# A change to a kernel

A Trainium2 kernel in Tile for eight cores. Each change is traced through the code before it is run; then its result is given, and at the end why.

## The inputs

From the reference program:

~~~python
kernel_name = 'mk_macaron_d1_jaxref_r8_0d8d45'
~~~

The reference program's inputs, by name, type and shape, before any split over the cores:

~~~text
L0_attn_x: bfloat16 [2, 1024, 128]
L0_attn_Wq: bfloat16 [128, 128]
L0_attn_Wk: bfloat16 [128, 128]
L0_attn_Wv: bfloat16 [128, 128]
L0_ffn_Wqkv: bfloat16 [6, 128, 3072]
L0_ffn_q_scale: bfloat16 [6, 64]
L0_ffn_k_scale: bfloat16 [6, 64]
L0_ffn_Wo: bfloat16 [6, 1024, 128]
L0_ffn_ln_g: bfloat16 [6, 128]
L0_ffn_ln_b: bfloat16 [6, 128]
L0_ffn_W1: bfloat16 [6, 128, 682]
L0_ffn_b1: bfloat16 [6, 682]
L0_ffn_W2: bfloat16 [6, 341, 128]
L0_ffn_b2: bfloat16 [6, 128]
~~~

## The kernel

This version passes the check below.

~~~python
import contextlib
import numpy as np
from concourse import bass, mybir
from concourse.kernels.custom_comms.mesh import tile_mesh_allgather_device
BF = mybir.dt.bfloat16
F32 = mybir.dt.float32
I32 = mybir.dt.int32
ACT = mybir.ActivationFunctionType
ALU = mybir.AluOpType
NOSYNC = mybir.DependencyInfo(mybir.DependencyClass.NoSync, mybir.DependencyReason.DATA)
NL = 6
C = 128
HX = 36
XW = HX + 2 * C
HK = 32
NH = 16
DI = 341
NEG = -30000.0
GROUPS = [list(range(8))]
A, B = 0, 1
def input_shard_spec():
    return {}
def _host_tables():
    half = np.arange(0, 64, 2, dtype=np.float64)
    inv_freq = 1.0 / 10000.0 ** (half / 64)
    base = (half + 0.4 * 64) / (1.4 * 64)
    t = np.arange(HK + 2 * C, dtype=np.float64)
    ang = inv_freq[:, None] * t[None, :]
    zeta = base[:, None] ** ((t[None, :] - 144.0) / 16.0)
    c, s = np.cos(ang), np.sin(ang)
    tabs = [c * zeta, s * zeta, c / zeta, s / zeta]
    return np.concatenate([np.tile(a, (4, 1))[:, None, :] for a in tabs], axis=1)
def _host_masks():
    j = np.arange(C)[:, None]
    a = np.arange(C)[None, :]
    own = np.where((a - j >= 0) & (a - j <= 32), 0.0, NEG)
    a32 = np.arange(32)[None, :]
    blk = np.where(a32 <= np.arange(32)[:, None], 0.0, NEG)
    mb = np.full((C, 160), NEG)
    mb[:, :C] = own
    mb[96:, C:] = blk
    ma = np.full((4, C, 4, 160), NEG)
    ma[:, :, :, :C] = own[None, :, None, :]
    for first in range(1, 4):
        for g in range(4):
            ma[first, 32 * g : 32 * g + 32, g, C:] = blk
    return mb, ma
def kernel(tc, ins, outs):
    nc = tc.nc
    out = outs[0]
    PS = bass.MemoryType.PSUM
    x_flat = ins["L0_attn_x"][:, :, :].rearrange("b n d -> (b n) d")
    def inline(name, arr, dt=F32):
        return nc.inline_tensor(np.ascontiguousarray(arr.astype(mybir.dt.np(dt))), name=name)
    n2_np = np.zeros((128, 4, 128))
    rb_np = np.zeros((128, 4, 128))
    for g in range(4):
        for h in range(4):
            n2_np[32 * h : 32 * h + 32, g, 32 * g + 8 * h : 32 * g + 8 * h + 8] = 1.0
            rb_np[32 * g + 8 * h, g, 32 * h : 32 * h + 32] = 1.0
    sel_np = np.zeros((128, NL, 162))
    for l in range(NL):
        sel_np[l, l, :] = 1.0
        sel_np[32 + l, l, :] = 1.0
    cparts = [np.concatenate([np.eye(128), np.full((128, 128), 1.0 / 128)], axis=1), np.eye(128) - 1.0 / 128, n2_np.reshape(128, 512), rb_np.reshape(128, 512), sel_np.reshape(128, NL * 162)]
    cpack_np = np.concatenate(cparts, axis=1)
    offs = np.cumsum([0] + [p.shape[1] for p in cparts])
    mask_b, mask_a = _host_masks()
    cpack_d = inline("cpack", cpack_np, BF)
    tabs_d = inline("rot_tabs", _host_tables())
    maskb_d = inline("mask_b", np.repeat(mask_b[:, None, :], 2, axis=1), BF)
    maska_d = inline("mask_a", mask_a, BF)
    flag_d = inline("flag_tab", np.repeat(np.array([0.0, 1.0, 1.0, 1.0])[:, None, None], 128, axis=1))
    pid = nc.partition_id()
    vpid = nc.vector.partition_id()
    mm = nc.tensor.matmul
    tt = nc.vector.tensor_tensor
    ts = nc.vector.tensor_scalar
    with contextlib.ExitStack() as st:
        const = st.enter_context(tc.tile_pool(name="const", bufs=1))
        wpool = st.enter_context(tc.tile_pool(name="weights", bufs=1))
        stg = st.enter_context(tc.tile_pool(name="stage", bufs=1))
        res = st.enter_context(tc.tile_pool(name="res", bufs=2))
        wk = st.enter_context(tc.tile_pool(name="work", bufs=1))
        wk2 = st.enter_context(tc.tile_pool(name="work2", bufs=2))
        wkg = st.enter_context(tc.tile_pool(name="workg", bufs=4))
        wkr = st.enter_context(tc.tile_pool(name="workr", bufs=8))
        wkq = st.enter_context(tc.tile_pool(name="workq", bufs=10))
        ps_a = st.enter_context(tc.tile_pool(name="ps_a", bufs=2, space=PS))
        ps_s = st.enter_context(tc.tile_pool(name="ps_s", bufs=1, space=PS))
        sbank = [ps_s.tile([128, 3, 160], F32, name=f"sb{h}") for h in range(4)]
        def keep_warm(prev, bank):
            i = mm(sbank[bank][:, :, :], lhsT=ident, rhs=cpack[:, 0:480], start=True, stop=True)
            after(i, prev)
            after(i, state["bank"][bank])
            state["bank"][bank] = i
            return i
        def psum(shape, name, dt=F32, tag="a"):
            return ps_a.tile(shape, dt, name=name, tag=tag)
        state = {"exp_after": None, "exp_insts": [], "slot": 0, "bank": [None] * 4}
        def after(inst, prev):
            if prev is not None:
                tc.add_manual_dep(inst.ins, prev.ins.name, NOSYNC, reason="activation table order")
        def act_exp(*a, **k):
            i = nc.scalar.activation(*a, **k)
            after(i, state["exp_after"])
            state["exp_insts"].append(i)
            return i
        state["exp_after"] = nc.scalar.preload_act_table_set("natural_log_exp_and_others")
        x_tok = const.tile([128, 3, 128], BF, name="x_tok")
        halo_start = ((pid + 7) % 8) * 256 + (256 - HX)
        nc.sync.dma_start(out=x_tok[:, 0:2, :], in_=x_flat[bass.ds(pid * 256, 256), :].rearrange("(a p) d -> p a d", p=128))
        nc.sync.dma_start(out=x_tok[0:HX, 2, :], in_=x_flat[bass.ds(halo_start, HX), :])
        cpack = const.tile([128, cpack_np.shape[1]], BF, name="cpack_b")
        nc.scalar.dma_start(out=cpack[:], in_=cpack_d[:, :])
        ident = cpack[:, 0:128]
        onesm = cpack[:, 128:256]
        cmat = cpack[:, offs[1] : offs[2]]
        n2sel = cpack[:, offs[2] : offs[3]].rearrange("p (g c) -> p g c", g=4)
        rbsel = cpack[:, offs[3] : offs[4]].rearrange("p (g c) -> p g c", g=4)
        sel = cpack[:, offs[4] : offs[5]].rearrange("p (l c) -> p l c", l=NL)
        flag = const.tile([128, 1], F32, name="flag")
        nc.scalar.dma_start(out=flag[:], in_=flag_d[bass.ds(pid % 4, 1), :, :].rearrange("o p s -> (o p) s"))
        wqk, wv, wo, w1, w2, raw = [], [], [], [], [], [None] * NL
        for l in range(NL):
            wqk.append(wpool.tile([128, 2, 4, 2, 128], BF, name=f"wqk{l}"))
            wv.append(wpool.tile([128, 1024], BF, name=f"wv{l}"))
            wo.append(wpool.tile([128, 8, 128], BF, name=f"wo{l}"))
            w1.append(wpool.tile([128, 2, 384], BF, name=f"w1_{l}"))
            w2.append(wpool.tile([128, 3, 128], BF, name=f"w2_{l}"))
        def load_weights(l):
            raw[l] = stg.tile([128, 2048], BF, name="wqk_raw")
            nc.sync.dma_start(out=raw[l][:], in_=ins["L0_ffn_Wqkv"][l, :, 0:2048])
            nc.sync.dma_start(out=wv[l][:], in_=ins["L0_ffn_Wqkv"][l, :, 2048:3072])
            nc.sync.dma_start(out=wo[l][:], in_=ins["L0_ffn_Wo"][l, :, :].rearrange("(c p) d -> p c d", p=128))
            nc.gpsimd.memset(w1[l][:, :, DI:384], 0.0)
            nc.sync.dma_start(out=w1[l][:, :, 0:DI], in_=ins["L0_ffn_W1"][l, :, :].rearrange("p (a f) -> p a f", a=2))
            nc.gpsimd.memset(w2[l][64:128, 2, :], 0.0)
            nc.sync.dma_start(out=w2[l][:, 0:2, :], in_=ins["L0_ffn_W2"][l, 0:256, :].rearrange("(c p) d -> p c d", p=128))
            nc.sync.dma_start(out=w2[l][0:85, 2, :], in_=ins["L0_ffn_W2"][l, 256:341, :])
        def prep_wqk(l, eng):
            for i in range(2):
                for g in range(4):
                    c = i * 1024 + g * 256
                    eng.tensor_copy(
                        wqk[l][:, i, g, :, :].rearrange("p s (h d) -> p s h d", h=4),
                        raw[l][:, c : c + 256].rearrange("p (h s d) -> p s h d", h=4, s=2),
                    )
        load_weights(0)
        tabs_f = wk.tile([128, 4, HK + 2 * C], F32, name="tabs_f", tag="big")
        nc.scalar.dma_start(out=tabs_f[:], in_=tabs_d[:, :, :])
        maskb = const.tile([128, 2, 160], BF, name="maskb")
        nc.scalar.dma_start(out=maskb[:], in_=maskb_d[:, :, :])
        maska = const.tile([128, 4, 160], BF, name="maska")
        nc.scalar.dma_start(out=maska[:], in_=maska_d[bass.ds(pid % 4, 1), :, :, :].rearrange("o p s q -> (o p) s q"))
        prow = const.tile([18, 128], BF, name="prow")
        qrow = const.tile([24, 128], BF, name="qrow")
        for i, nm in enumerate(["L0_ffn_b2", "L0_ffn_ln_g", "L0_ffn_ln_b"]):
            nc.gpsimd.dma_start(out=prow[6 * i : 6 * i + 6, :], in_=ins[nm][:, :])
        for i, nm in enumerate(["L0_ffn_q_scale", "L0_ffn_k_scale"]):
            for hf in range(2):
                r = (i * 2 + hf) * 6
                nc.gpsimd.dma_start(out=qrow[r : r + 6, 0:32], in_=ins[nm][:, hf * 32 : hf * 32 + 32])
        b1all = const.tile([128, 2, 384], BF, name="b1all")
        nc.gpsimd.memset(b1all[:], 0.0)
        nc.gpsimd.dma_start(out=b1all[0:NL, :, 0:DI], in_=ins["L0_ffn_b1"][:, :].rearrange("l (a f) -> l a f", a=2))
        vt = [[const.tile([128, NH, 65], BF, name=f"vt{c}{k}") for k in range(2)] for c in range(2)]
        vhs = [const.tile([128, 4, 65], BF, name=f"vh{k}") for k in range(2)]
        xzb = [const.tile([128, 640], BF, name=f"xz{k}") for k in range(2)]
        for k in range(2):
            nc.gpsimd.memset(xzb[k][:], 0.0)
        pbuf = [const.tile([128, 4, 4, 256], BF, name=f"pb{c}") for c in range(2)]
        epst = const.tile([128, 1], F32, name="epst")
        nc.vector.memset(epst[:], 1e-5)
        for c in range(2):
            for k in range(2):
                nc.gpsimd.memset(vt[c][k][:, :, 64:65], 1.0)
            nc.gpsimd.memset(vhs[c][:, :, 64:65], 1.0)
            nc.gpsimd.memset(pbuf[c][:, :, :, 160:256], 0.0)
        lnk = const.tile([128, 1], F32, name="lnk")
        nc.vector.memset(lnk[:], float(10.0 * np.log(2.0)))
        blnsel = const.tile([128, NL, 128], BF, name="blnsel")
        nc.gpsimd.memset(blnsel[:], 0.0)
        rs_all = const.tile([128, 2 * NL * 2, NH], F32, name="rs_all")
        for rep in range(1, 4):
            nc.vector.tensor_copy(qrow[:, rep * 32 : rep * 32 + 32], qrow[:, 0:32])
        pp = psum([128, 128], "pt", BF)
        nc.tensor.transpose(pp[:, 0:18], prow[:, :], ident[0:18, 0:18])
        nc.tensor.transpose(pp[:, 64:88], qrow[:, :], ident[0:24, 0:24])
        pcol = const.tile([128, 128], F32, name="pcol")
        nc.vector.tensor_copy(pcol[:, 0:18], pp[:, 0:18])
        nc.vector.tensor_copy(pcol[:, 64:88], pp[:, 64:88])
        for l in range(NL):
            nc.vector.tensor_copy(blnsel[:, l, 32 + l : 33 + l], pcol[:, 12 + l : 13 + l])
        nqs = const.tile([128, 24], F32, name="nqs")
        ts(nqs[:], pcol[:, 64:88], -1.0, None, op0=ALU.mult)
        def prep_bias(l):
            for part in range(2):
                pb = psum([128, 384], "pb")
                mm(pb[:], lhsT=blnsel[:, l, :], rhs=w1[l][:, part, :], start=True, stop=True)
                tt(b1all[32:64, part, :], b1all[32:64, part, :], pb[32:64, :], op=ALU.add)
        tabs = [None] * NL
        def prep_tab(l, eng):
            tb = const.tile([128, 2, 2, 2, HK + 2 * C], BF, name=f"tab{l}")
            for i in range(2):
                qa = pcol[:, 64 + (2 * i) * 6 + l : 65 + (2 * i) * 6 + l]
                qb = pcol[:, 64 + (2 * i + 1) * 6 + l : 65 + (2 * i + 1) * 6 + l]
                nqb = nqs[:, (2 * i + 1) * 6 + l : (2 * i + 1) * 6 + l + 1]
                cs, sn = tabs_f[:, 2 * i, :], tabs_f[:, 2 * i + 1, :]
                eng.tensor_scalar(tb[:, 0, i, 0, :], cs, qa, None, op0=ALU.mult)
                eng.tensor_scalar(tb[:, 0, i, 1, :], cs, qb, None, op0=ALU.mult)
                eng.tensor_scalar(tb[:, 1, i, 0, :], sn, qa, None, op0=ALU.mult)
                eng.tensor_scalar(tb[:, 1, i, 1, :], sn, nqb, None, op0=ALU.mult)
            tabs[l] = tb
        def layer_norm(src, n):
            xc = psum([128, n], "xc")
            i = mm(xc[:], lhsT=cmat, rhs=src, start=True, stop=True)
            keep_warm(i, 0)
            keep_warm(i, 1)
            sq = wk.tile([128, XW], BF, name="lnsq")
            nc.scalar.activation(sq[:, 0:n], xc[:], ACT.Square)
            var = psum([128, n], "var")
            i = mm(var[:], lhsT=onesm, rhs=sq[:, 0:n], start=True, stop=True)
            keep_warm(i, 2)
            keep_warm(i, 3)
            keep_warm(i, 0)
            y = wk.tile([128, XW], F32, name="rstd")
            act_exp(y[:, 0:n], var[:], ACT.Ln, bias=epst[:, 0:1])
            act_exp(y[:, 0:n], y[:, 0:n], ACT.Exp, scale=-0.5)
            return xc, y
        def shift_cols(x, c0, n, name):
            xs = wk2.tile([128, n], BF, name=name)
            nc.gpsimd.tensor_copy(xs[0:64, :], x[0:64, c0 : c0 + n])
            nc.vector.tensor_copy(xs[64:128, :], x[64:128, c0 - 1 : c0 + n - 1])
            return xs
        def project(c, l, par, xs):
            o = HK if c == A else 0
            own = xs[:, o : o + C]
            t0 = HK + c * C
            tb = tabs[l]
            n2 = psum([128, 2, C], "n2")
            pr = []
            for g in range(4):
                pt = psum([128, 2, 2, C], "proj", tag="p")
                for i in range(2):
                    for s in range(2):
                        mm(pt[:, i, s, :], lhsT=wqk[l][:, i, g, s, :], rhs=own, start=True, stop=True)
                qk = wkg.tile([128, 2, 2, C], BF, name="qk")
                nc.scalar.copy(qk[:], pt[:])
                sq = wk2.tile([128, 2, 2, C], BF, name="sq")
                tt(sq[:], qk[:], qk[:], op=ALU.mult)
                for s in range(2):
                    i = mm(n2[:], lhsT=n2sel[:, g, :], rhs=sq[:, :, s, :], start=(g == 0 and s == 0), stop=(g == 3 and s == 1))
                keep_warm(i, g)
                p = wk2.tile([128, 2, 4, C], BF, name="rot")
                qkm = qk[:].rearrange("p i s t -> p (i s) t")
                tt(
                    p[:],
                    qkm.unsqueeze(1).broadcast_to([128, 2, 4, C]),
                    tb[:, :, :, :, t0 : t0 + C].rearrange("p j i s t -> p j (i s) t"),
                    op=ALU.mult,
                )
                pa = wkr.tile([128, 2, 2, C], BF, name="rota")
                p1 = p[:, 0, :, :].rearrange("p (i s) t -> p i s t", i=2)
                p2 = p[:, 1, :, :].rearrange("p (i s) t -> p i s t", i=2)
                nc.gpsimd.tensor_tensor(pa[:], p1, p2[:, :, ::-1, :], op=ALU.add)
                pr.append(pa)
            lnt = wk.tile([128, 2 * C + HK], F32, name=f"lnt{c}")
            ts(lnt[:, 0 : 2 * C], n2[:].rearrange("p i t -> p (i t)"), 1e-24, None, op0=ALU.max)
            pah = None
            if c == A:
                ph = psum([128, 4, 2, HK], "projh", tag="p")
                for g in range(4):
                    for s in range(2):
                        mm(ph[:, g, s, :], lhsT=wqk[l][:, 1, g, s, :], rhs=xs[:, 0:HK], start=True, stop=True)
                kh = wk.tile([128, 4, 2, HK], BF, name="kh")
                nc.scalar.copy(kh[:], ph[:])
                sqh = wk.tile([128, 4, 2, HK], BF, name="sqh")
                tt(sqh[:], kh[:], kh[:], op=ALU.mult)
                n2h = psum([128, HK], "n2h")
                for g in range(4):
                    for s in range(2):
                        mm(n2h[:], lhsT=n2sel[:, g, :], rhs=sqh[:, g, s, :], start=(g == 0 and s == 0), stop=(g == 3 and s == 1))
                ts(lnt[:, 2 * C : 2 * C + HK], n2h[:], 1e-24, None, op0=ALU.max)
                pph = [wk.tile([128, 4, 2, HK], BF, name=f"roth{j}") for j in range(2)]
                for j in range(2):
                    tt(pph[j][:], kh[:], tb[:, j, 1, :, 0:HK].unsqueeze(1).broadcast_to([128, 4, 2, HK]), op=ALU.mult)
                pah = wk.tile([128, 4, 2, HK], BF, name="rotha")
                tt(pah[:], pph[0][:], pph[1][:, :, ::-1, :], op=ALU.add)
                xz = xzb[par]
                nc.gpsimd.tensor_copy(xz[:].rearrange("p (g c) -> p g c", c=160)[:, :, 0:HK], xs[:, 0:HK].unsqueeze(1).broadcast_to([128, 4, HK]))
                pv = psum([128, 4, 64], "vhps", tag="p")
                for g in range(4):
                    mm(pv[:], lhsT=xz[:, g * C : g * C + C], rhs=wv[l][:, g * 256 : g * 256 + 256], start=(g == 0), stop=(g == 3))
                nc.scalar.copy(vhs[par][:, :, 0:64], pv[:])
            for hf in range(2):
                pv = psum([128, 8, 64], "vps", tag="p")
                mm(pv[:], lhsT=own, rhs=wv[l][:, hf * 512 : hf * 512 + 512], start=True, stop=True)
                nc.scalar.copy(vt[c][par][:, hf * 8 : hf * 8 + 8, 0:64], pv[:])
            return pr, pah, lnt
        def normalize(c, pr, pah, lnt):
            w = 2 * C + (HK if c == A else 0)
            rb = wk.tile([128, 2 * C + HK], BF, name=f"rb{c}")
            act_exp(lnt[:, 0:w], lnt[:, 0:w], ACT.Ln, scale=float(2.0**20))
            act_exp(rb[:, 0:w], lnt[:, 0:w], ACT.Exp, scale=-0.5, bias=lnk[:, 0:1])
            qf = []
            for g in range(4):
                rp = psum([128, 2, C], "rp")
                mm(rp[:], lhsT=rbsel[:, g, :], rhs=rb[:, 0 : 2 * C], start=True, stop=True)
                rps = wkg.tile([128, 2, C], BF, name="rps")
                nc.scalar.copy(rps[:], rp[:])
                f = wkq.tile([128, 2, 2, C], BF, name="qf")
                tt(f[:], pr[g][:], rps[:].unsqueeze(2).broadcast_to([128, 2, 2, C]), op=ALU.mult)
                qf.append(f)
            kfh = None
            if c == A:
                rph = psum([128, 4, HK], "rph")
                for g in range(4):
                    mm(rph[:, g, :], lhsT=rbsel[:, g, :], rhs=rb[:, 2 * C : w], start=True, stop=True)
                kfh = wk2.tile([128, 2, 4, HK], BF, name="kfh")
                tt(kfh[:], pah[:].rearrange("p g s t -> p s g t"), rph[:].unsqueeze(1).broadcast_to([128, 2, 4, HK]), op=ALU.mult)
            return qf, kfh
        def attend(c, l, par, idx, qf, kfh, qfa):
            pb = pbuf[c]
            aT = []
            def scores(g):
                z = state["slot"] % 3
                state["slot"] += 1
                msk = maska[:, g, :] if c == A else maskb[:, 0, :]
                for h in range(4):
                    i = mm(sbank[h][:, z, :], lhsT=ident, rhs=msk, start=True, stop=False)
                    after(i, state["bank"][h])
                first = True
                for s in range(2):
                    for h in range(4):
                        r = slice(32 * h, 32 * h + 32)
                        lw = kfh[r, s, :, :].rearrange("p g t -> p (g t)") if c == A else qfa[g][r, 1, s, :]
                        k = mm(
                            sbank[h][:, z, C:160],
                            lhsT=lw,
                            rhs=qf[g][r, 0, s, 0:32],
                            start=False,
                            stop=False,
                            tile_position=(32 * h, 0),
                        )
                        after(k, i)
                for s in range(2):
                    for h in range(4):
                        r = slice(32 * h, 32 * h + 32)
                        state["bank"][h] = mm(
                            sbank[h][:, z, 0:C],
                            lhsT=qf[g][r, 1, s, :],
                            rhs=qf[g][r, 0, s, :],
                            start=False,
                            stop=(s == 1),
                            tile_position=(32 * h, 0),
                        )
                        after(state["bank"][h], k)
                for h in range(4):
                    act_exp(pb[:, h, g, 0:160], sbank[h][:, z, :], ACT.Exp, scale=8.0)
            def values(g):
                o = psum([128, 4, 65], "o")
                for h in range(4):
                    pvv = vhs[par][:, h, :] if c == A else vt[A][par][:, 4 * g + h, :]
                    mm(o[:, h, :], lhsT=pb[:, h, g, 0:C], rhs=vt[c][par][:, 4 * g + h, :], start=True, stop=False)
                    mm(o[:, h, :], lhsT=pb[:, h, g, C:256], rhs=pvv, start=False, stop=True)
                rs = rs_all[:, idx, 4 * g : 4 * g + 4]
                nc.vector.reciprocal(rs.unsqueeze(2), o[:, :, 64:65])
                on = wkg.tile([128, 4, 64], BF, name="on")
                tt(on[:], o[:, :, 0:64], rs.unsqueeze(2).broadcast_to([128, 4, 64]), op=ALU.mult)
                tp = psum([128, 2, C], "aT", BF, tag="p")
                for q in range(2):
                    nc.tensor.transpose(tp[:, q, :], on[:, 2 * q : 2 * q + 2, :].rearrange("p a d -> p (a d)"), ident)
                a = wkg.tile([128, 2, C], BF, name="aTs")
                nc.scalar.copy(a[:], tp[:])
                aT.append(a)
            for g in range(4):
                scores(g)
                if g > 0:
                    values(g - 1)
            values(3)
            yo = psum([128, C], "yo")
            for p in range(8):
                mm(yo[:], lhsT=wo[l][:, p, :], rhs=aT[p // 2][:, p % 2, :], start=(p == 0), stop=(p == 7))
            return yo
        def ffn_norm(l, x1):
            n = XW - 2
            xs = shift_cols(x1, 2, n, "xf")
            xc, y = layer_norm(xs[:], n)
            xn = wk.tile([128, n], BF, name="xn")
            nc.vector.scalar_tensor_tensor(xn[:], xc[:], pcol[:, 6 + l : 7 + l], y[:, 0:n], op0=ALU.mult, op1=ALU.mult)
            return xn
        def ffn(c, l, x1, x2, xn, gelu_after):
            a, e = (0, 162) if c == A else (162, 290)
            n = e - a
            pg = psum([128, 3, n], "pg", tag="p")
            pa = psum([128, 3, n], "pa", tag="p")
            for part, t in ((1, pg), (0, pa)):
                for j in range(3):
                    mm(t[:, j, :], lhsT=b1all[:, part, j * 128 : j * 128 + 128], rhs=sel[:, l, 0:n], start=True, stop=False)
                    mm(t[:, j, :], lhsT=w1[l][:, part, j * 128 : j * 128 + 128], rhs=xn[:, a:e], start=False, stop=True)
            gl = wk.tile([128, 3, n], BF, name=f"gl{c}")
            gi = nc.scalar.activation(gl[:], pg[:], ACT.Gelu)
            after(gi, gelu_after)
            ht = wk.tile([128, 3, n], BF, name=f"ht{c}")
            tt(ht[:], pa[:], gl[:], op=ALU.mult)
            y2 = psum([128, n], "y2")
            for j in range(3):
                i = mm(y2[:], lhsT=w2[l][:, j, :], rhs=ht[:, j, :], start=(j == 0), stop=(j == 2))
            keep_warm(i, 1 + c)
            nc.vector.scalar_tensor_tensor(x2[:, 2 + a : 2 + e], y2[:], pcol[:, l : l + 1], x1[:, 2 + a : 2 + e], op0=ALU.add, op1=ALU.add)
            if c == A:
                ts(x2[:, 2:HX], x2[:, 2:HX], flag[:, 0:1], None, op0=ALU.mult)
            return gi
        def halo_exchange(src, dst):
            ev = wk.tile([128, 8, HX], F32, name="halo_all")
            with tc.collective(replica_groups=GROUPS, shared_outs=[ev[:]], sems=1) as cc:
                inc = cc.remote_dma_broadcast_einops(ev[:], src, remote_sem=cc.sems[0], repeat="R p f -> S p R f")
                cc.wait_inc(cc.sems[0], inc, acquire=[ev[:]])
            ts(dst, ev[:, bass.ds((vpid + 7) % 8, 1), :].rearrange("p o f -> p (o f)"), flag[:, 0:1], None, op0=ALU.mult)
        def layer(l, stage, x):
            par = l % 2
            xsa = shift_cols(x, HX - HK, HK + C, "xsa")
            xsb = shift_cols(x, HX + C, C, "xsb")
            pja = project(A, l, par, xsa)
            pjb = project(B, l, par, xsb)
            qfa, kfh = normalize(A, *pja)
            qfb, _ = normalize(B, *pjb)
            idx = (stage * NL + l) * 2
            x1 = res.tile([128, XW], F32, name="x1")
            yb = attend(B, l, par, idx + 1, qfb, None, qfa)
            tt(x1[:, HX + C :], x[:, HX + C :], yb[:], op=ALU.add)
            halo_exchange(x1[:, XW - HX :], x1[:, 0:HX])
            ya = attend(A, l, par, idx, qfa, kfh, None)
            tt(x1[:, HX : HX + C], x[:, HX : HX + C], ya[:], op=ALU.add)
            xn = ffn_norm(l, x1)
            gp = nc.scalar.preload_act_table_set("gelu_and_others")
            for i in state["exp_insts"]:
                after(gp, i)
            state["exp_insts"] = []
            x2 = res.tile([128, XW], F32, name="x2")
            g1 = ffn(A, l, x1, x2, xn, gp)
            g2 = ffn(B, l, x1, x2, xn, gp)
            ep = nc.scalar.preload_act_table_set("natural_log_exp_and_others")
            after(ep, g1)
            after(ep, g2)
            state["exp_after"] = ep
            return x2
        xt = const.tile([128, HX + 2 * C], BF, name="xt")
        for j, (o, n) in enumerate([(HX, 128), (HX + 128, 128), (0, HX)]):
            tp = psum([128, 128], "tp", BF)
            nc.tensor.transpose(tp[:, 0:n], x_tok[0:n, j, :], ident[0:n, 0:n])
            nc.vector.tensor_copy(xt[:, o : o + n], tp[:, 0:n])
        x = res.tile([128, XW], F32, name="x2")
        xc, y = layer_norm(xt[:], XW)
        tt(x[:], xc[:], y[:], op=ALU.mult)
        ts(x[:, 0:HX], x[:, 0:HX], flag[:, 0:1], None, op0=ALU.mult)
        prep_wqk(0, nc.vector)
        prep_tab(0, nc.vector)
        prep_bias(0)
        for l in range(NL):
            if l + 1 < NL:
                load_weights(l + 1)
            x = layer(l, 0, x)
            if l + 1 < NL:
                prep_wqk(l + 1, nc.gpsimd)
                prep_tab(l + 1, nc.gpsimd)
                prep_bias(l + 1)
        x1f = const.tile([128, 2 * C], F32, name="x1f")
        nc.vector.scalar_tensor_tensor(x1f[:], x[:, HX:], 0.5, xt[:, HX:], op0=ALU.mult, op1=ALU.add)
        wat0 = const.tile([128, 3, 128], BF, name="wat")
        for i, nm in enumerate(["L0_attn_Wq", "L0_attn_Wk", "L0_attn_Wv"]):
            nc.gpsimd.dma_start(out=wat0[:, i, :], in_=ins[nm][:, :])
        wtp = psum([128, 3, 128], "wtp", BF)
        for i in range(3):
            nc.tensor.transpose(wtp[:, i, :], wat0[:, i, :], ident)
        wat = const.tile([128, 3, 128], BF, name="watT")
        nc.vector.tensor_copy(wat[:], wtp[:])
        xb1 = const.tile([128, 2 * C], BF, name="xb1")
        nc.vector.tensor_copy(xb1[:], x1f[:])
        mine = const.tile([128, 2 * C], BF, name="mine")
        xc, y = layer_norm(xb1[:], 2 * C)
        tt(mine[:], xc[:], y[:, 0 : 2 * C], op=ALU.mult)
        every = wk.tile([128, 8, 2 * C], BF, name="every", tag="ev")
        tile_mesh_allgather_device(tc, every[:], mine[:], "R p f -> S p R f", replica_groups=GROUPS)
        gb = [pbuf[c][:].rearrange("p h g q -> p (h g q)").rearrange("p (n q) -> p n q", n=4) for c in range(2)]
        gslot = [gb[0][:, 0, :], gb[0][:, 1, :], gb[0][:, 2, :], gb[1][:, 0, :], gb[0][:, 3, :], gb[1][:, 1, :], gb[1][:, 2, :]]
        nc.vector.tensor_copy(gslot[6].rearrange("p (r f) -> p r f", r=4), every[:, bass.ds(vpid & 4, 4), :])
        kfl = gslot[6]
        kT = gslot[0]
        for hf in range(2):
            pk = psum([128, 512], "pk")
            mm(pk[:], lhsT=wat[:, 1, :], rhs=kfl[:, hf * 512 : (hf + 1) * 512], start=True, stop=True)
            nc.scalar.copy(kT[:, hf * 512 : (hf + 1) * 512], pk[:])
        qT = const.tile([128, 2 * C], BF, name="qT")
        pq = psum([128, 2 * C], "pq")
        mm(pq[:], lhsT=wat[:, 0, :], rhs=mine[:], start=True, stop=True)
        nc.vector.tensor_copy(qT[:], pq[:])
        vg = gslot[1].rearrange("p (a b) -> p a b", a=8)
        for hf in range(2):
            pv = psum([128, 512], "pvg")
            for j in range(4):
                mm(pv[:, j * 128 : (j + 1) * 128], lhsT=kfl[:, (hf * 4 + j) * 128 : (hf * 4 + j + 1) * 128], rhs=wat[:, 2, :], start=True, stop=True)
            nc.scalar.copy(vg[:, hf * 4 : hf * 4 + 4, :].rearrange("p a b -> p (a b)"), pv[:])
        og = [None, None]
        for t in range(2):
            sl, mx = [], const.tile([128, 4], F32, name=f"mx{t}")
            for hf in range(2):
                sg = psum([128, 512], "sg")
                mm(sg[:], lhsT=qT[:, t * 128 : (t + 1) * 128], rhs=kT[:, hf * 512 : (hf + 1) * 512], start=True, stop=True)
                nc.vector.tensor_reduce(mx[:, hf : hf + 1], sg[:], axis=mybir.AxisListType.X, op=ALU.max)
                sl.append(sg)
            tt(mx[:, 2:3], mx[:, 0:1], mx[:, 1:2], op=ALU.max)
            ts(mx[:, 2:3], mx[:, 2:3], -1.0, None, op0=ALU.mult)
            pg = gslot[2 + t]
            sm = const.tile([128, 4], F32, name=f"sm{t}")
            for hf in range(2):
                act_exp(pg[:, hf * 512 : (hf + 1) * 512], sl[hf][:], ACT.Exp, bias=mx[:, 2:3], accum_out=sm[:, hf : hf + 1])
            tt(sm[:, 2:3], sm[:, 0:1], sm[:, 1:2], op=ALU.add)
            nc.vector.reciprocal(sm[:, 3:4], sm[:, 2:3])
            ts(pg, pg, sm[:, 3:4], float(1.0 / np.sqrt(128.0)), op0=ALU.mult, op1=ALU.mult)
            ptb = gslot[4 + t].rearrange("p (a b) -> p a b", a=8)
            for hf in range(2):
                tp = psum([128, 512], "tpg", BF)
                for j in range(4):
                    nc.tensor.transpose(tp[:, j * 128 : (j + 1) * 128], pg[:, (hf * 4 + j) * 128 : (hf * 4 + j + 1) * 128], ident)
                nc.vector.tensor_copy(ptb[:, hf * 4 : hf * 4 + 4, :].rearrange("p a b -> p (a b)"), tp[:])
            og[t] = psum([128, C], "og")
            for j in range(8):
                mm(og[t][:], lhsT=vg[:, j, :], rhs=ptb[:, j, :], start=(j == 0), stop=(j == 7))
        x2f = const.tile([128, 2 * C], F32, name="x2f")
        x2fb = const.tile([128, 2 * C], BF, name="x2fb")
        for t in range(2):
            tt(x2f[:, t * C : t * C + C], x1f[:, t * C : t * C + C], og[t][:], op=ALU.add)
            nc.vector.tensor_copy(x2fb[:, t * C : t * C + C], x2f[:, t * C : t * C + C])
        for c in range(2):
            nc.gpsimd.memset(pbuf[c][:, :, :, 160:256], 0.0)
        x = res.tile([128, XW], F32, name="x2")
        xc, y = layer_norm(x2fb[:], 2 * C)
        tt(x[:, HX:], xc[:], y[:, 0 : 2 * C], op=ALU.mult)
        halo_exchange(x[:, XW - HX :], x[:, 0:HX])
        for l in range(NL):
            x = layer(l, 1, x)
        fin = const.tile([128, 2 * C], BF, name="fin")
        nc.vector.scalar_tensor_tensor(fin[:], x[:, HX:], 0.5, x2f[:], op0=ALU.mult, op1=ALU.add)
        fo = psum([128, 2, 128], "fo", BF)
        for t in range(2):
            nc.tensor.transpose(fo[:, t, :], fin[:, t * 128 : (t + 1) * 128], ident)
        fot = const.tile([128, 2, 128], BF, name="fot")
        nc.vector.tensor_copy(fot[:], fo[:])
        every3 = wk.tile([128, 8, 256], BF, name="every3", tag="ev")
        tile_mesh_allgather_device(tc, every3[:], fot[:].rearrange("p a d -> p (a d)"), "R p f -> S p R f", replica_groups=GROUPS)
        ofl = out[:, :, :].rearrange("b n d -> (b n) d").rearrange("(r a p) d -> p r a d", r=8, a=2)
        e3 = every3[:].rearrange("p r (a d) -> p r a d", a=2)
        for r in range(8):
            eng = nc.sync if r % 2 == 0 else nc.scalar
            eng.dma_start(out=ofl[:, r], in_=e3[:, r])
~~~

## The check

Each version is built for the chip and then run in the instruction-level simulator with its race detector on. The run must end, and the outputs must be finite and agree with the reference within bounds. A version can fail by a data race, a semaphore race, a deadlock, NaN or inf, wrong values, a read of memory that it has not written, or a refusal by the build. The simulator fills memory that was never written with NaN and refuses most reads of bytes that still belong to an earlier tile. Tile gives a tile its slot at its first write; tiles of one tag take their slots in the order in which the code first writes them, while other ready work may be reordered; a deadlock over slots is found when the kernel is built.

## Change 1, to the kernel above

~~~diff
--- before.py
+++ after.py
@@ -36,14 +36,13 @@
     own = np.where((a - j >= 0) & (a - j <= 32), 0.0, NEG)
     a32 = np.arange(32)[None, :]
     blk = np.where(a32 <= np.arange(32)[:, None], 0.0, NEG)
-    mb = np.full((C, 160), NEG)
-    mb[:, :C] = own
-    mb[96:, C:] = blk
-    ma = np.full((4, C, 4, 160), NEG)
+    ma = np.full((5, C, 4, 160), NEG)
     ma[:, :, :, :C] = own[None, :, None, :]
-    for first in range(1, 4):
+    for first in range(1, 5):
         for g in range(4):
             ma[first, 32 * g : 32 * g + 32, g, C:] = blk
+    mb = ma[4]
+    ma = ma[:4]
     return mb, ma
 def kernel(tc, ins, outs):
     nc = tc.nc
@@ -68,7 +67,7 @@
     mask_b, mask_a = _host_masks()
     cpack_d = inline("cpack", cpack_np, BF)
     tabs_d = inline("rot_tabs", _host_tables())
-    maskb_d = inline("mask_b", np.repeat(mask_b[:, None, :], 2, axis=1), BF)
+    maskb_d = inline("mask_b", mask_b, BF)
     maska_d = inline("mask_a", mask_a, BF)
     flag_d = inline("flag_tab", np.repeat(np.array([0.0, 1.0, 1.0, 1.0])[:, None, None], 128, axis=1))
     pid = nc.partition_id()
@@ -97,7 +96,7 @@
             return i
         def psum(shape, name, dt=F32, tag="a"):
             return ps_a.tile(shape, dt, name=name, tag=tag)
-        state = {"exp_after": None, "exp_insts": [], "slot": 0, "bank": [None] * 4}
+        state = {"exp_after": None, "exp_insts": [], "slot": 0, "bank": [None] * 4, "pe": None}
         def after(inst, prev):
             if prev is not None:
                 tc.add_manual_dep(inst.ins, prev.ins.name, NOSYNC, reason="activation table order")
@@ -149,7 +148,7 @@
         load_weights(0)
         tabs_f = wk.tile([128, 4, HK + 2 * C], F32, name="tabs_f", tag="big")
         nc.scalar.dma_start(out=tabs_f[:], in_=tabs_d[:, :, :])
-        maskb = const.tile([128, 2, 160], BF, name="maskb")
+        maskb = const.tile([128, 4, 160], BF, name="maskb")
         nc.scalar.dma_start(out=maskb[:], in_=maskb_d[:, :, :])
         maska = const.tile([128, 4, 160], BF, name="maska")
         nc.scalar.dma_start(out=maska[:], in_=maska_d[bass.ds(pid % 4, 1), :, :, :].rearrange("o p s q -> (o p) s q"))
@@ -165,17 +164,19 @@
         nc.gpsimd.memset(b1all[:], 0.0)
         nc.gpsimd.dma_start(out=b1all[0:NL, :, 0:DI], in_=ins["L0_ffn_b1"][:, :].rearrange("l (a f) -> l a f", a=2))
         vt = [[const.tile([128, NH, 65], BF, name=f"vt{c}{k}") for k in range(2)] for c in range(2)]
-        vhs = [const.tile([128, 4, 65], BF, name=f"vh{k}") for k in range(2)]
+        vhs = [[const.tile([128, 4, 65], BF, name=f"vh{c}{k}") for k in range(2)] for c in range(2)]
         xzb = [const.tile([128, 640], BF, name=f"xz{k}") for k in range(2)]
         for k in range(2):
             nc.gpsimd.memset(xzb[k][:], 0.0)
         pbuf = [const.tile([128, 4, 4, 256], BF, name=f"pb{c}") for c in range(2)]
+        tiny = const.tile([128, 1], F32, name="tiny")
+        nc.vector.memset(tiny[:], 1e-36)
         epst = const.tile([128, 1], F32, name="epst")
         nc.vector.memset(epst[:], 1e-5)
         for c in range(2):
             for k in range(2):
                 nc.gpsimd.memset(vt[c][k][:, :, 64:65], 1.0)
-            nc.gpsimd.memset(vhs[c][:, :, 64:65], 1.0)
+                nc.gpsimd.memset(vhs[c][k][:, :, 64:65], 1.0)
             nc.gpsimd.memset(pbuf[c][:, :, :, 160:256], 0.0)
         lnk = const.tile([128, 1], F32, name="lnk")
         nc.vector.memset(lnk[:], float(10.0 * np.log(2.0)))
@@ -212,18 +213,20 @@
                 eng.tensor_scalar(tb[:, 1, i, 0, :], sn, qa, None, op0=ALU.mult)
                 eng.tensor_scalar(tb[:, 1, i, 1, :], sn, nqb, None, op0=ALU.mult)
             tabs[l] = tb
-        def layer_norm(src, n):
+        def layer_norm(src, n, warm=False):
             xc = psum([128, n], "xc")
             i = mm(xc[:], lhsT=cmat, rhs=src, start=True, stop=True)
-            keep_warm(i, 0)
-            keep_warm(i, 1)
+            if warm:
+                keep_warm(i, 0)
+                keep_warm(i, 1)
             sq = wk.tile([128, XW], BF, name="lnsq")
             nc.scalar.activation(sq[:, 0:n], xc[:], ACT.Square)
             var = psum([128, n], "var")
             i = mm(var[:], lhsT=onesm, rhs=sq[:, 0:n], start=True, stop=True)
-            keep_warm(i, 2)
-            keep_warm(i, 3)
-            keep_warm(i, 0)
+            if warm:
+                keep_warm(i, 2)
+                keep_warm(i, 3)
+                keep_warm(i, 0)
             y = wk.tile([128, XW], F32, name="rstd")
             act_exp(y[:, 0:n], var[:], ACT.Ln, bias=epst[:, 0:1])
             act_exp(y[:, 0:n], y[:, 0:n], ACT.Exp, scale=-0.5)
@@ -233,12 +236,12 @@
             nc.gpsimd.tensor_copy(xs[0:64, :], x[0:64, c0 : c0 + n])
             nc.vector.tensor_copy(xs[64:128, :], x[64:128, c0 - 1 : c0 + n - 1])
             return xs
-        def project(c, l, par, xs):
-            o = HK if c == A else 0
-            own = xs[:, o : o + C]
+        def project(c, l, par, xs, warm):
+            own = xs[:, HK : HK + C]
+            halo = xs[:, 0:HK]
             t0 = HK + c * C
             tb = tabs[l]
-            n2 = psum([128, 2, C], "n2")
+            n2 = psum([128, 2 * C], "n2")
             pr = []
             for g in range(4):
                 pt = psum([128, 2, 2, C], "proj", tag="p")
@@ -251,7 +254,8 @@
                 tt(sq[:], qk[:], qk[:], op=ALU.mult)
                 for s in range(2):
                     i = mm(n2[:], lhsT=n2sel[:, g, :], rhs=sq[:, :, s, :], start=(g == 0 and s == 0), stop=(g == 3 and s == 1))
-                keep_warm(i, g)
+                if warm:
+                    keep_warm(i, g)
                 p = wk2.tile([128, 2, 4, C], BF, name="rot")
                 qkm = qk[:].rearrange("p i s t -> p (i s) t")
                 tt(
@@ -265,131 +269,140 @@
                 p2 = p[:, 1, :, :].rearrange("p (i s) t -> p i s t", i=2)
                 nc.gpsimd.tensor_tensor(pa[:], p1, p2[:, :, ::-1, :], op=ALU.add)
                 pr.append(pa)
-            lnt = wk.tile([128, 2 * C + HK], F32, name=f"lnt{c}")
-            ts(lnt[:, 0 : 2 * C], n2[:].rearrange("p i t -> p (i t)"), 1e-24, None, op0=ALU.max)
-            pah = None
-            if c == A:
-                ph = psum([128, 4, 2, HK], "projh", tag="p")
-                for g in range(4):
-                    for s in range(2):
-                        mm(ph[:, g, s, :], lhsT=wqk[l][:, 1, g, s, :], rhs=xs[:, 0:HK], start=True, stop=True)
-                kh = wk.tile([128, 4, 2, HK], BF, name="kh")
-                nc.scalar.copy(kh[:], ph[:])
-                sqh = wk.tile([128, 4, 2, HK], BF, name="sqh")
-                tt(sqh[:], kh[:], kh[:], op=ALU.mult)
-                n2h = psum([128, HK], "n2h")
-                for g in range(4):
-                    for s in range(2):
-                        mm(n2h[:], lhsT=n2sel[:, g, :], rhs=sqh[:, g, s, :], start=(g == 0 and s == 0), stop=(g == 3 and s == 1))
-                ts(lnt[:, 2 * C : 2 * C + HK], n2h[:], 1e-24, None, op0=ALU.max)
-                pph = [wk.tile([128, 4, 2, HK], BF, name=f"roth{j}") for j in range(2)]
-                for j in range(2):
-                    tt(pph[j][:], kh[:], tb[:, j, 1, :, 0:HK].unsqueeze(1).broadcast_to([128, 4, 2, HK]), op=ALU.mult)
-                pah = wk.tile([128, 4, 2, HK], BF, name="rotha")
-                tt(pah[:], pph[0][:], pph[1][:, :, ::-1, :], op=ALU.add)
-                xz = xzb[par]
-                nc.gpsimd.tensor_copy(xz[:].rearrange("p (g c) -> p g c", c=160)[:, :, 0:HK], xs[:, 0:HK].unsqueeze(1).broadcast_to([128, 4, HK]))
-                pv = psum([128, 4, 64], "vhps", tag="p")
-                for g in range(4):
-                    mm(pv[:], lhsT=xz[:, g * C : g * C + C], rhs=wv[l][:, g * 256 : g * 256 + 256], start=(g == 0), stop=(g == 3))
-                nc.scalar.copy(vhs[par][:, :, 0:64], pv[:])
+            ph = psum([128, 4, 2, HK], "projh", tag="p")
+            for g in range(4):
+                for s in range(2):
+                    mm(ph[:, g, s, :], lhsT=wqk[l][:, 1, g, s, :], rhs=halo, start=True, stop=True)
+            kh = wk.tile([128, 4, 2, HK], BF, name="kh")
+            nc.scalar.copy(kh[:], ph[:])
+            sqh = wk.tile([128, 4, 2, HK], BF, name="sqh")
+            nc.gpsimd.tensor_tensor(sqh[:], kh[:], kh[:], op=ALU.mult)
+            n2h = psum([128, HK], "n2h")
+            for g in range(4):
+                for s in range(2):
+                    mm(n2h[:], lhsT=n2sel[:, g, :], rhs=sqh[:, g, s, :], start=(g == 0 and s == 0), stop=(g == 3 and s == 1))
+            pph = [wk.tile([128, 4, 2, HK], BF, name=f"roth{j}") for j in range(2)]
+            for j in range(2):
+                tt(pph[j][:], kh[:], tb[:, j, 1, :, t0 - HK : t0].unsqueeze(1).broadcast_to([128, 4, 2, HK]), op=ALU.mult)
+            pah = wk.tile([128, 4, 2, HK], BF, name=f"rotha{c}")
+            nc.gpsimd.tensor_tensor(pah[:], pph[0][:], pph[1][:, :, ::-1, :], op=ALU.add)
+            xz = xzb[c]
+            nc.gpsimd.tensor_copy(xz[:].rearrange("p (g c) -> p g c", c=160)[:, :, 0:HK], halo.unsqueeze(1).broadcast_to([128, 4, HK]))
             for hf in range(2):
                 pv = psum([128, 8, 64], "vps", tag="p")
                 mm(pv[:], lhsT=own, rhs=wv[l][:, hf * 512 : hf * 512 + 512], start=True, stop=True)
                 nc.scalar.copy(vt[c][par][:, hf * 8 : hf * 8 + 8, 0:64], pv[:])
-            return pr, pah, lnt
-        def normalize(c, pr, pah, lnt):
-            w = 2 * C + (HK if c == A else 0)
-            rb = wk.tile([128, 2 * C + HK], BF, name=f"rb{c}")
-            act_exp(lnt[:, 0:w], lnt[:, 0:w], ACT.Ln, scale=float(2.0**20))
-            act_exp(rb[:, 0:w], lnt[:, 0:w], ACT.Exp, scale=-0.5, bias=lnk[:, 0:1])
+            pv = psum([128, 4, 64], "vhps", tag="p")
+            for g in range(4):
+                mm(pv[:], lhsT=xz[:, g * C : g * C + C], rhs=wv[l][:, g * 256 : g * 256 + 256], start=(g == 0), stop=(g == 3))
+            nc.scalar.copy(vhs[c][par][:, :, 0:64], pv[:])
+            return pr, pah, n2, n2h
+        def normalize(c, pr, pah, n2, n2h, warm):
+            w = 2 * C + HK
+            lnt = wk.tile([128, w], F32, name=f"lnt{c}")
+            rb = wk.tile([128, w], BF, name=f"rb{c}")
+            act_exp(lnt[:, 0 : 2 * C], n2[:], ACT.Ln, scale=float(2.0**20), bias=tiny[:, 0:1])
+            act_exp(lnt[:, 2 * C : w], n2h[:], ACT.Ln, scale=float(2.0**20), bias=tiny[:, 0:1])
+            act_exp(rb[:], lnt[:], ACT.Exp, scale=-0.5, bias=lnk[:, 0:1])
+            ts(rb[:], rb[:], 1e12, None, op0=ALU.min)
             qf = []
+            rph = psum([128, 4, HK], "rph")
+            for g in range(4):
+                mm(rph[:, g, :], lhsT=rbsel[:, g, :], rhs=rb[:, 2 * C : w], start=True, stop=True)
+            kfh = wk2.tile([128, 2, 4, HK], BF, name="kfh")
+            tt(kfh[:], pah[:].rearrange("p g s t -> p s g t"), rph[:].unsqueeze(1).broadcast_to([128, 2, 4, HK]), op=ALU.mult)
             for g in range(4):
                 rp = psum([128, 2, C], "rp")
-                mm(rp[:], lhsT=rbsel[:, g, :], rhs=rb[:, 0 : 2 * C], start=True, stop=True)
+                i = mm(rp[:], lhsT=rbsel[:, g, :], rhs=rb[:, 0 : 2 * C], start=True, stop=True)
+                if warm:
+                    keep_warm(i, g)
                 rps = wkg.tile([128, 2, C], BF, name="rps")
                 nc.scalar.copy(rps[:], rp[:])
                 f = wkq.tile([128, 2, 2, C], BF, name="qf")
                 tt(f[:], pr[g][:], rps[:].unsqueeze(2).broadcast_to([128, 2, 2, C]), op=ALU.mult)
                 qf.append(f)
-            kfh = None
-            if c == A:
-                rph = psum([128, 4, HK], "rph")
-                for g in range(4):
-                    mm(rph[:, g, :], lhsT=rbsel[:, g, :], rhs=rb[:, 2 * C : w], start=True, stop=True)
-                kfh = wk2.tile([128, 2, 4, HK], BF, name="kfh")
-                tt(kfh[:], pah[:].rearrange("p g s t -> p s g t"), rph[:].unsqueeze(1).broadcast_to([128, 2, 4, HK]), op=ALU.mult)
             return qf, kfh
-        def attend(c, l, par, idx, qf, kfh, qfa):
+        def attend(c, l, par, idx, qf, kfh):
             pb = pbuf[c]
-            aT = []
+            msk = maska if c == A else maskb
+            outs_g = [None] * 4
+            aT = [None] * 4
+            yo = [None]
+            def chain(i):
+                after(i, state["pe"])
+                state["pe"] = i
+                return i
             def scores(g):
                 z = state["slot"] % 3
                 state["slot"] += 1
-                msk = maska[:, g, :] if c == A else maskb[:, 0, :]
                 for h in range(4):
-                    i = mm(sbank[h][:, z, :], lhsT=ident, rhs=msk, start=True, stop=False)
+                    i = chain(mm(sbank[h][:, z, :], lhsT=ident, rhs=msk[:, g, :], start=True, stop=False))
                     after(i, state["bank"][h])
-                first = True
                 for s in range(2):
                     for h in range(4):
                         r = slice(32 * h, 32 * h + 32)
-                        lw = kfh[r, s, :, :].rearrange("p g t -> p (g t)") if c == A else qfa[g][r, 1, s, :]
-                        k = mm(
-                            sbank[h][:, z, C:160],
-                            lhsT=lw,
-                            rhs=qf[g][r, 0, s, 0:32],
-                            start=False,
-                            stop=False,
-                            tile_position=(32 * h, 0),
+                        chain(
+                            mm(
+                                sbank[h][:, z, C:160],
+                                lhsT=kfh[r, s, :, :].rearrange("p g t -> p (g t)"),
+                                rhs=qf[g][r, 0, s, 0:32],
+                                start=False,
+                                stop=False,
+                                tile_position=(32 * h, 0),
+                            )
                         )
-                        after(k, i)
                 for s in range(2):
                     for h in range(4):
                         r = slice(32 * h, 32 * h + 32)
-                        state["bank"][h] = mm(
-                            sbank[h][:, z, 0:C],
-                            lhsT=qf[g][r, 1, s, :],
-                            rhs=qf[g][r, 0, s, :],
-                            start=False,
-                            stop=(s == 1),
-                            tile_position=(32 * h, 0),
+                        state["bank"][h] = chain(
+                            mm(
+                                sbank[h][:, z, 0:C],
+                                lhsT=qf[g][r, 1, s, :],
+                                rhs=qf[g][r, 0, s, :],
+                                start=False,
+                                stop=(s == 1),
+                                tile_position=(32 * h, 0),
+                            )
                         )
-                        after(state["bank"][h], k)
                 for h in range(4):
                     act_exp(pb[:, h, g, 0:160], sbank[h][:, z, :], ACT.Exp, scale=8.0)
             def values(g):
                 o = psum([128, 4, 65], "o")
                 for h in range(4):
-                    pvv = vhs[par][:, h, :] if c == A else vt[A][par][:, 4 * g + h, :]
-                    mm(o[:, h, :], lhsT=pb[:, h, g, 0:C], rhs=vt[c][par][:, 4 * g + h, :], start=True, stop=False)
-                    mm(o[:, h, :], lhsT=pb[:, h, g, C:256], rhs=pvv, start=False, stop=True)
+                    chain(mm(o[:, h, :], lhsT=pb[:, h, g, 0:C], rhs=vt[c][par][:, 4 * g + h, :], start=True, stop=False))
+                    chain(mm(o[:, h, :], lhsT=pb[:, h, g, C:256], rhs=vhs[c][par][:, h, :], start=False, stop=True))
                 rs = rs_all[:, idx, 4 * g : 4 * g + 4]
                 nc.vector.reciprocal(rs.unsqueeze(2), o[:, :, 64:65])
                 on = wkg.tile([128, 4, 64], BF, name="on")
                 tt(on[:], o[:, :, 0:64], rs.unsqueeze(2).broadcast_to([128, 4, 64]), op=ALU.mult)
+                outs_g[g] = on
+            def turn(g):
                 tp = psum([128, 2, C], "aT", BF, tag="p")
                 for q in range(2):
-                    nc.tensor.transpose(tp[:, q, :], on[:, 2 * q : 2 * q + 2, :].rearrange("p a d -> p (a d)"), ident)
+                    chain(nc.tensor.transpose(tp[:, q, :], outs_g[g][:, 2 * q : 2 * q + 2, :].rearrange("p a d -> p (a d)"), ident))
                 a = wkg.tile([128, 2, C], BF, name="aTs")
                 nc.scalar.copy(a[:], tp[:])
-                aT.append(a)
-            for g in range(4):
-                scores(g)
-                if g > 0:
-                    values(g - 1)
-            values(3)
-            yo = psum([128, C], "yo")
-            for p in range(8):
-                mm(yo[:], lhsT=wo[l][:, p, :], rhs=aT[p // 2][:, p % 2, :], start=(p == 0), stop=(p == 7))
-            return yo
-        def ffn_norm(l, x1):
-            n = XW - 2
-            xs = shift_cols(x1, 2, n, "xf")
-            xc, y = layer_norm(xs[:], n)
-            xn = wk.tile([128, n], BF, name="xn")
-            nc.vector.scalar_tensor_tensor(xn[:], xc[:], pcol[:, 6 + l : 7 + l], y[:, 0:n], op0=ALU.mult, op1=ALU.mult)
-            return xn
+                aT[g] = a
+            def mix(g):
+                if yo[0] is None:
+                    yo[0] = psum([128, C], "yo")
+                for q in range(2):
+                    p = 2 * g + q
+                    chain(mm(yo[0][:], lhsT=wo[l][:, p, :], rhs=aT[g][:, q, :], start=(p == 0), stop=(p == 7)))
+            for u in range(7):
+                if u < 4:
+                    scores(u)
+                if 0 <= u - 2 < 4:
+                    turn(u - 2)
+                if 0 <= u - 1 < 4:
+                    values(u - 1)
+                if 0 <= u - 3 < 4:
+                    mix(u - 3)
+            return yo[0]
+        def ffn_norm(l, x1, c0, n, xn, warm):
+            xs = shift_cols(x1, c0, n, f"xf{n}")
+            xc, y = layer_norm(xs[:], n, warm)
+            nc.vector.scalar_tensor_tensor(xn[:, c0 - 2 : c0 - 2 + n], xc[:], pcol[:, 6 + l : 7 + l], y[:, 0:n], op0=ALU.mult, op1=ALU.mult)
         def ffn(c, l, x1, x2, xn, gelu_after):
             a, e = (0, 162) if c == A else (162, 290)
             n = e - a
@@ -407,7 +420,6 @@
             y2 = psum([128, n], "y2")
             for j in range(3):
                 i = mm(y2[:], lhsT=w2[l][:, j, :], rhs=ht[:, j, :], start=(j == 0), stop=(j == 2))
-            keep_warm(i, 1 + c)
             nc.vector.scalar_tensor_tensor(x2[:, 2 + a : 2 + e], y2[:], pcol[:, l : l + 1], x1[:, 2 + a : 2 + e], op0=ALU.add, op1=ALU.add)
             if c == A:
                 ts(x2[:, 2:HX], x2[:, 2:HX], flag[:, 0:1], None, op0=ALU.mult)
@@ -420,20 +432,20 @@
             ts(dst, ev[:, bass.ds((vpid + 7) % 8, 1), :].rearrange("p o f -> p (o f)"), flag[:, 0:1], None, op0=ALU.mult)
         def layer(l, stage, x):
             par = l % 2
+            idx = (stage * NL + l) * 2
+            xsb = shift_cols(x, HX + C - HK, HK + C, "xsb")
             xsa = shift_cols(x, HX - HK, HK + C, "xsa")
-            xsb = shift_cols(x, HX + C, C, "xsb")
-            pja = project(A, l, par, xsa)
-            pjb = project(B, l, par, xsb)
-            qfa, kfh = normalize(A, *pja)
-            qfb, _ = normalize(B, *pjb)
-            idx = (stage * NL + l) * 2
             x1 = res.tile([128, XW], F32, name="x1")
-            yb = attend(B, l, par, idx + 1, qfb, None, qfa)
+            xn = wk.tile([128, XW - 2], BF, name="xn")
+            qfb, kfhb = normalize(B, *project(B, l, par, xsb, True), True)
+            qfa, kfha = normalize(A, *project(A, l, par, xsa, False), False)
+            yb = attend(B, l, par, idx + 1, qfb, kfhb)
             tt(x1[:, HX + C :], x[:, HX + C :], yb[:], op=ALU.add)
             halo_exchange(x1[:, XW - HX :], x1[:, 0:HX])
-            ya = attend(A, l, par, idx, qfa, kfh, None)
+            ya = attend(A, l, par, idx, qfa, kfha)
             tt(x1[:, HX : HX + C], x[:, HX : HX + C], ya[:], op=ALU.add)
-            xn = ffn_norm(l, x1)
+            ffn_norm(l, x1, HX + C + 1, C - 1, xn, False)
+            ffn_norm(l, x1, 2, XW - 1 - C, xn, True)
             gp = nc.scalar.preload_act_table_set("gelu_and_others")
             for i in state["exp_insts"]:
                 after(gp, i)
~~~

### Trace

1. The hunks in order:
 - Host masks: `ma` has 5 rows, `mb = ma[4]` is (128, 4, 160), and `ma[:4]` keeps its old shape. `maskb` becomes `[128, 4, 160]`.
 - `state` gains `"pe"`. `vhs` is indexed `[c][k]`. `tiny` is new.
 - `layer_norm` and `project` take `warm`.
 - `project` computes halo keys and values for both chunks, with `xzb[c]`. It returns `n2` and `n2h` still in PSUM (tag "a").
 - `normalize` reads those with Ln and caps `rb` at 1e12.
 - `attend` chains its PE instructions, uses `kfh` for both chunks, and splits into scores, turn, values and mix.
 - `ffn_norm` runs on two column ranges. `keep_warm` leaves `ffn`.
 - `layer` does B before A.

2. Masks. Does `maskb` still express B's halo? The old B mask put `blk` on rows 96..127, the last 32 keys of A. Now `lhsT=kfh[r, s, :, :].rearrange("p g t -> p (g t)")` gives M=128 rows ordered (g, t), and `ma[first, 32 * g : 32 * g + 32, g, C:] = blk` opens exactly rows 32g..32g+31 for group g. `range(1, 5)` includes row 4. The other rows hold -30000 and become 0 after exp. `msk[:, g, :]` is [128, 160], matching `sbank[h][:, z, :]`. The DMA shapes agree at [128, 4, 160].

3. Halo columns for B. `xsb = shift_cols(x, HX + C - HK, HK + C, "xsb")` starts at 36+128-32 = 132, so columns 0..31 are x 132..163, the last 32 of A (36..163). `own` is x 164..291. The rotation uses `tb[:, j, 1, :, t0 - HK : t0]`. For B t0=160, giving 128..159, the angles A's own last 32 keys had (A covers 32..159). For A it is 0..31. The upper half reads from 131, and A's reads start at 3, while `x2[:, 2:HX]` is written. No unwritten column is touched.

4. Halo values. `xz` places halo g at 160g. Slice g starts at 128g, so the halo falls at rows 32g: 0, 32, 64, 96. The rest stays at the memset zero, since only those columns are ever rewritten. `pv` accumulates four matmuls in one bank, start at g=0, giving row (g, t) head 4g+h, which is what `vhs[c][par][:, h, :]` needs. Column 64 is set by `memset(vhs[c][k][:, :, 64:65], 1.0)` for all four tiles. Columns 160..255 of `pbuf` are zeroed, and zeroed again before stage 1.

5. PSUM slots of tag "a", two buffers. Do `n2` and `n2h`, now held longer, starve anything? First-write order for B: n2, n2h, rph, rp×4; then A the same. Between n2 and its Ln every other PSUM tile in `project` but n2h has tag "p". rph waits on the Ln of n2, and rp0 on the Ln of n2h; neither Ln needs a later "a" tile. rph ends with the `kfh` multiply, whose `pah` comes from GpSimd SBUF work. No cycle.

6. `attend` by hand. u=0: scores0. u=1: scores1, values0 (o0). u=2: scores2, turn0, values1 (o1). u=3: scores3, turn1, values2 (o2), mix0 (yo). u=4: turn2, values3 (o3), mix1. u=5: turn3, mix2. u=6: mix3. o2 takes o0's slot, yo takes o1's, o3 takes o2's; each freed tile has only the reciprocal and multiply left, and those depend on nothing later. `outs_g[g]` is set one trip before `turn(g)`, and `aT[g]` one before `mix(g)`. `on` and `aTs` have four buffers each. Every chain edge points from earlier code to later code, so no loop arises here.

7. Accumulation bits. The Trainium skill's PSUM page says a first matmul clears bits of the whole bank on the quadrants written. Mask matmuls with `start=True` clear other z slots, but the chain finishes each scores(g) before the next begins. In `o`, pair h is completed before pair h+1 starts. `yo` has its own bank with one start at p=0. `keep_warm` follows `state["bank"]`, and the next mask follows it. Row tiles h write four different banks, so the row-tile collision does not occur.

8. Norms. Can `Ln` meet zero? On flag-0 cores A's halo x is zero, so n2h=0. `bias=tiny[:, 0:1]` makes the argument 1e-36, Ln ≈ -82.9, and Exp(41.4+6.9) ≈ 1e21, which is finite in bf16. `ts(rb[:], rb[:], 1e12, None, op0=ALU.min)` returns it to the old cap (1e-24 gave 1e12). Keys are 0 there, so the product is 0, and the flag-0 mask hides those keys anyway. `tiny` is written by VectorE at setup. ScalarE reading fp32 PSUM is legal.

9. Shapes and engines. `n2` is now [128, 256] while `rhs=sq[:, :, s, :]` is [128, 2, 128]; 256 elements each, the mirror of `rp` fed from a flat `rb`. GpSimd's new operations, `sqh` and `pah`, read `kh` and `pph`, all SBUF. The multiply for `kfh` has one PSUM input, `rph`.

10. `ffn_norm`. First call: c0=165, n=127, xn 163..289, reading x1 164..291, all from yb. Second: c0=2, n=163, xn 0..162, reading x1 1..164. Together they cover 290 columns. `lnsq` and `rstd` have one buffer each, and the second call's first writes wait on the first's readers. Tags "xf127" and "xf163" differ.

11. Buffers. `qf` has 10 slots with 8 live; `rota` 8 with 4 to 8 live; `kfh` 2 for B and A. `kh`, `sqh` and `roth` are single, but B's use ends without A's. `rotha{c}` is separate.

12. SBUF space per partition, rounded to 32 bytes: const 78432, weights 62976, stage 4096, res 4736, work 22304, work2 9664, workg 10240, workr 8192, workq 10240. The sum is 210880. The skill's SBUF page gives about 208 KiB, leaving about 1,900. Growth here is 640 + 1088 + 32 + 512 + 128 = 2400. Whatever the all-gather helper may allocate is not printed; the printed tiles fit.

13. Halo exchange keeps its place between attend(B) and attend(A). `ev` is read by the flag multiply before reuse, and the sources are `x1[:, XW - HX :]`, written from yb. The added PE chain does not wait on the collective: A's scores use `x`, not `x1`.

14. Weighing: no fault was met. The riskiest new access is B's halo score and value path through `kfh` and `vhs[B]`, closed by `ma[first, 32 * g : 32 * g + 32, g, C:] = blk` with the 160-spaced `xz`. The remaining doubt is the SBUF margin of about 1,900 bytes. The forecast is a pass.

Verdict before the run: it passes the check (chance of passing: 85 in 100).

### Result

The version passed the check.

## Why change 1 passed

A near version produced NaN or inf:

~~~text
concourse.bass_interp.WorkerFailure: Worker process crashed during simulation: 1 (exit code 1), 5 (exit code 1)
Worker 1 raised bass_rust.NonfiniteError: dt.float32@n2h_536_set:[[32, 128], [1, 32]]_acted has 4096 nonfinite elements, 100%
(The other workers' errors are in this exception's `raised`, and on stderr.)
~~~

From that version to this one:

~~~diff
--- before.py
+++ after.py
@@ -170,4 +170,6 @@
             nc.gpsimd.memset(xzb[k][:], 0.0)
         pbuf = [const.tile([128, 4, 4, 256], BF, name=f"pb{c}") for c in range(2)]
+        tiny = const.tile([128, 1], F32, name="tiny")
+        nc.vector.memset(tiny[:], 1e-36)
         epst = const.tile([128, 1], F32, name="epst")
         nc.vector.memset(epst[:], 1e-5)
@@ -300,6 +302,6 @@
             lnt = wk.tile([128, w], F32, name=f"lnt{c}")
             rb = wk.tile([128, w], BF, name=f"rb{c}")
-            act_exp(lnt[:, 0 : 2 * C], n2[:], ACT.Ln, scale=float(2.0**20))
-            act_exp(lnt[:, 2 * C : w], n2h[:], ACT.Ln, scale=float(2.0**20))
+            act_exp(lnt[:, 0 : 2 * C], n2[:], ACT.Ln, scale=float(2.0**20), bias=tiny[:, 0:1])
+            act_exp(lnt[:, 2 * C : w], n2h[:], ACT.Ln, scale=float(2.0**20), bias=tiny[:, 0:1])
             act_exp(rb[:], lnt[:], ACT.Exp, scale=-0.5, bias=lnk[:, 0:1])
             ts(rb[:], rb[:], 1e12, None, op0=ALU.min)
~~~

The near version broke at chunk A's `Ln` over `n2h`; `layer` runs chunk B's `Ln` first, but B's halo is not zeroed. The old kernel floored the sums with `ts(lnt[:, 2 * C : 2 * C + HK], n2h[:], 1e-24, None, op0=ALU.max)`; this change deletes that and lets ScalarE read PSUM directly.

Where `flag` is 0, `ts(x[:, 0:HX], x[:, 0:HX], flag[:, 0:1], None, op0=ALU.mult)` zeroes chunk A's halo, so its projected keys and every `n2h` entry are exactly 0. The near version took `Ln` of 2^20 times 0. Its message reports 4096 nonfinite elements, 100%, in the activation's result over its `n2h` read (the name ends in `_acted`): 128 by 32, the whole halo tile.

The failing workers are 1 and 5, four apart like the two cores with `pid % 4` equal to 0. That the workers count from one is likely, not shown.

`bias=tiny[:, 0:1]` makes the argument 1e-36. `Ln` then gives about -82.9, `Exp` about 1e21, and `ts(rb[:], rb[:], 1e12, None, op0=ALU.min)` restores the old cap. The later cap alone could not help, because the check stops at the `Ln` output. The deciding rule, that a nonfinite activation result ends the run, comes from the message; the ScalarE page's `func(scale * in + bias)` gives the repair's arithmetic.

On a chip. No chip run of this version is shown, and a pass in the simulator leaves that open.

The trace in hindsight. The forecast was right. Step 8 decided it: it asked whether `Ln` could meet zero, found the zero halo on flag-0 cores, and closed on `tiny` and the cap; its figures -82.9, 1e21 and 1e12 recount correctly. Step 12's recount agrees: 210880 bytes used, about 1,900 left, 2400 of growth. Step 12 rested on the unprinted all-gather helper; the pass settles that doubt, since the build accepted the space.

To carry over. When a floor before a logarithm is removed so that ScalarE can read PSUM directly, find which cores feed it exact zeros and check that a bias inside the `Ln` keeps the argument positive; a cap after the `Exp` is too late for this checker.
